# A change to a kernel

A Trainium2 kernel in raw Bass. Each change is traced through the code before it is run; then its result is given, and at the end why.

## The inputs

From the reference program:

~~~python
kernel_name = 'mk_decoder_postln_d1_seqx_r4_4ad5f7'
~~~

The reference program's inputs, by name, type and shape:

~~~text
x: float32 [16, 256, 256]
ctx_1024: float32 [16, 77, 256]
mask_BxSxS2_if1: int32 [16, 256, 77]
L0_attn_Wq: float32 [256, 1024]
L0_attn_Wk: float32 [256, 1024]
L0_attn_Wv: float32 [256, 1024]
L0_attn_Wo: float32 [1024, 256]
L0_attn_Wa: float32 [256, 16]
L0_attn_ba: float32 [16]
L0_xattn_Wq: float32 [256, 256]
L0_xattn_bq: float32 [256]
L0_xattn_Wk: float32 [256, 256]
L0_xattn_bk: float32 [256]
L0_xattn_Wv: float32 [256, 256]
L0_xattn_bv: float32 [256]
L0_xattn_Wo: float32 [256, 256]
L0_xattn_bo: float32 [256]
L0_ffn_router_w: float32 [8, 256]
L0_ffn_gate_w: float32 [8, 256, 512]
L0_ffn_gate_b: float32 [8, 512]
L0_ffn_up_w: float32 [8, 256, 512]
L0_ffn_up_b: float32 [8, 512]
L0_ffn_down_w: float32 [8, 512, 256]
L0_ffn_down_b: float32 [8, 256]
~~~

## The kernel

This version passes the check below. Parts that the changes do not touch are left out, as marked.

~~~python
from contextlib import ExitStack
import concourse.bass as bass
from concourse import mybir
F32 = mybir.dt.float32
F32R = mybir.dt.float32r
BF16 = mybir.dt.bfloat16
I32 = mybir.dt.int32
U32 = mybir.dt.uint32
ALU = mybir.AluOpType
ACT = mybir.ActivationFunctionType
AX = mybir.AxisListType
P = 128
LN_EPS = 1e-5
META = 4
class Shapes:
    def __init__(self, x, wq, ctx, gate_w):
        self.counted = []
        self.B, self.N, self.D = x.shape
        self.NB = self.N // P
        self.KC = self.D // P
        self.H = 16
        self.DH = wq.shape[1] // self.H
        self.PAIRS = self.H // 2
        self.S2 = ctx.shape[1]
        self.E, _, self.FF = gate_w.shape
    def semaphore(self, nc, name):
        self.counted.append(nc.alloc_semaphore(name))
# ... lines 28 to 32 left out
class CrossInputs:
# ... lines 34 to 39 left out
        def sb(name, shape, dt=F32):
            return ctx.enter_context(nc.sbuf_tensor(name, shape, dt))
# ... lines 42 to 62 left out
    def turn(self, pe, n, bank):
# ... lines 64 to 73 left out
        else:
            for k in range(KC):
                for half in range(2):
                    j = 2 * (n - 5) + half
                    rows, first = self.block_rows(j), (2 * k + half) * P
                    mm = pe.transpose(bank[:, first:first + rows], self.ctx_rows[0:rows, j, k * P:(k + 1) * P],
                                      ident[0:rows, 0:rows])
        return mm
    def keep(self, act, n, bank):
# ... lines 83 to 87 left out
        first = 2 * (n - 5) * P
        rows = P + self.block_rows(2 * (n - 5) + 1)
        return act.copy(self.ctxT[:, :, first:first + rows], bank.rearrange("p (k n) -> p k n", k=KC)[:, :, 0:rows])
    def load(self, sp, part):
        ctx_in, mask, wq, bq, wk, bk, wv, bv, wo, bo, router_w = self.sources
        KC, D, FULL, LEFT, loaded = self.KC, self.D, self.FULL, self.LEFT, self.loaded
        STRIPS = P // 32
        if part == 0:
            for rows, b_in in ((self.bv_rows, bv), (self.bo_rows, bo)):
                sp.dma_start(rows[:], b_in.rearrange("(a n) -> a n", a=1).to_broadcast([P, D])).then_inc(self.bias_loaded, 16)
            for n, w in enumerate((wq, wk, wv)):
                sp.dma_start(self.w_raw[n][:], w.rearrange("(k p) n -> p k n", p=P)).then_inc(loaded, 16)
            return
        if part == 1:
            ctx_flat = ctx_in.rearrange("b s d -> (b s) d")
            sp.dma_start(self.ctx_rows[:, 0:FULL, :], ctx_flat[0:FULL * P, :].rearrange("(j p) d -> p j d", p=P)).then_inc(loaded, 16)
            sp.dma_start(self.ctx_rows[0:LEFT, FULL, :], ctx_flat[FULL * P:self.ROWS, :]).then_inc(loaded, 16)
            sp.dma_start(self.mask_in[:], mask.rearrange("b (k p) s -> b p k s", p=P)[0]).then_inc(self.mask_loaded, 16)
            return
        wo_slots = self.w_raw[3][:].rearrange("p k (r t x) -> p k r t x", r=STRIPS, t=KC)
        wo_heads = wo.rearrange("(k p) (t r x) -> p k r t x", p=P, t=KC, r=STRIPS)
        for t in range(KC):
            for k in range(KC):
                sp.dma_start(wo_slots[:, k, :, t, :], wo_heads[:, k, :, t, :]).then_inc(loaded, 16)
        sp.dma_start(self.rw_rows[:], router_w).then_inc(loaded, 16)
        for col, b_in in ((self.bq_col, bq), (self.bk_col, bk)):
            sp.dma_start(col[:], b_in.rearrange("(k p) -> p k", p=P), allow_slow_non_contiguous=True).then_inc(loaded, 16)
def linear_attention(nc, sh, cross, x, wq, wk, wv, wo, wa, ba, x1_dram, x1_bo_dram):
    B, N, D, H, DH, NB, KC, PAIRS = sh.B, sh.N, sh.D, sh.H, sh.DH, sh.NB, sh.KC, sh.PAIRS
    PW = H * DH
    HALF = PW // 2
    HEADS_HALF = HALF // DH
# ... lines 120 to 125 stand in the diff
            return ctx.enter_context(nc.sbuf_tensor(name, shape, dt))
        def ps(name, shape, dt=F32):
            return ctx.enter_context(nc.psum_tensor(name, shape, dt))
        def sem(name):
            return sh.semaphore(nc, name)
        w_raw = [sb(f"a_w_raw{n}", [P, KC, PW]) for n in range(2)]
        w_hi = [sb(f"a_w_hi{n}", [P, KC, PW], F32R) for n in range(3)]
        w_lo = [sb(f"a_w_lo{n}", [P, KC, PW], F32R) for n in range(3)]
        wo_hi, wo_lo = sb("a_wo_hi", [P, PAIRS, D], F32R), sb("a_wo_lo", [P, PAIRS, D], F32R)
        wa_raw = sb("a_wa_raw", [P, KC, H])
# ... lines 136 to 142 stand in the diff
        cT = sb("a_cT", [H, N])
        c_col = [sb(f"a_c_col{n}", [P, NB, H]) for n in range(2)]
        c_rows = [sb(f"a_c_rows{n}", [P, 2, N]) for n in range(ROWS_AHEAD)]
        c_dram = nc.dram_tensor("a_c_scratch", [B, H, N], F32).ap()
        qk_exp, qk_relu = sb("a_qk_exp", [P, 2, N]), sb("a_qk_relu", [P, 2, N])
        qk = [sb(f"a_qk{g}", [P, 2, N]) for g in range(PAIRS)]
# ... lines 149 to 155 stand in the diff
        stats, mv = sb("a_stats", [P, NB, 6]), sb("a_mv", [P, NB, 2])
        ln_var, rstd = sb("a_ln_var", [P, NB]), sb("a_rstd", [P, NB])
        eps_col, den_eps = sb("a_eps_col", [P, 1]), sb("a_den_eps", [P, 1])
        x1, x1_bo = sb("a_x1", [P, NB, D]), sb("a_x1_bo", [P, NB, D])
        ps_mix = ps("a_ps_mix", [P, 512])
        ps_qk = ps("a_ps_qk", [P, 2, N])
        ps_zc = ps("a_ps_zc", [P, 512])
        ps_s = [ps(f"a_ps_s{h}", [P, 512]) for h in range(2)]
        ps_o = [ps(f"a_ps_o{n}", [P, 2, N]) for n in range(2)]
        ps_y = ps("a_ps_y", [P, NB, D])
        c_view = ps_zc[:, N:N + NB * H].rearrange("p (b h) -> p b h", b=NB)
        zT_view = ps_zc[0:H, 0:N]
        ident_ready, consts_ready = sem("a_ident_ready"), sem("a_consts_ready")
        consts_step = sem("a_consts_step")
        raw_loaded = [sem(f"a_raw_loaded{n}") for n in range(4)]
        small_loaded = sem("a_small_loaded")
        w_hi_done, w_lo_done = sem("a_w_hi_done"), sem("a_w_lo_done")
        wa_hi_done, wa_lo_done = sem("a_wa_hi_done"), sem("a_wa_lo_done")
        x_in_loaded, x_res_loaded, x1_stored = sem("a_x_in_loaded"), sem("a_x_res_loaded"), cross.x1_stored
        cross_turned, cross_kept, halves_step = sem("a_cross_turned"), sem("a_cross_kept"), sem("a_halves_step")
        pool_turns, vec_turns = sem("a_pool_turns"), sem("a_vec_turns")
        xT_made, x_hi_done, x_lo_done = sem("a_xT_made"), sem("a_x_hi_done"), sem("a_x_lo_done")
# ... lines 178 to 183 stand in the diff
        s_made = sem("a_s_made")
        decay_exp = [sem(f"a_decay_exp{h}") for h in range(2)]
        decay_masked = [sem(f"a_decay_masked{h}") for h in range(2)]
        probs_done = [sem(f"a_probs_done{h}") for h in range(2)]
        keys_summed, o_made, ln_done, rden_done = (
            sem("a_keys_summed"), sem("a_o_made"), sem("a_ln_done"), sem("a_rden_done"))
        oT_done, oT_hi_done, oT_lo_done, y_added = (
            sem("a_oT_done"), sem("a_oT_hi_done"), sem("a_oT_lo_done"), sem("a_y_added"))
        resid_done, ln_step, var_ready, rstd_step, x1_ready, x1_bo_ready = (
            sem("a_resid_done"), sem("a_ln_step"), sem("a_var_ready"), sem("a_rstd_step"), sem("a_x1_ready"), sem("a_x1_bo_ready"))
        block = ctx.enter_context(nc.Block())
        x_rows = x.rearrange("b (k p) d -> b p k d", p=P)
        x1_rows = x1_dram.rearrange("b (k p) d -> b p k d", p=P)
        x1_bo_rows = x1_bo_dram.rearrange("b (k p) d -> b p k d", p=P)
        def raw_view(n):
            return w_raw[n % 2][:] if n < 3 else w_raw[n % 2][:].rearrange("p k (g n) -> p (k g) n", n=D)
        w_parts = [(w_hi[n], w_lo[n]) for n in range(3)] + [(wo_hi, wo_lo)]
        flat_qk = ps_qk[:].rearrange("p a n -> p (a n)")
        flat_o = [t[:].rearrange("p a n -> p (a n)") for t in ps_o]
        banks = [ps_mix[:], flat_qk, ps_zc[:], ps_s[0][:], ps_s[1][:], flat_o[0], flat_o[1]]
        EARLY_TURNS = 4
        def has(b, ahead):
            return not isinstance(b, int) or 0 <= b + ahead < B
        def all_sequences(eng, sequence):
            for b in range(B):
                sequence(b, b % 2)
        def back(b, par, g, steps):
            return (b, par, g - steps) if g >= steps else (b - 1, 1 - par, g - steps + PAIRS)
        def projected_before(b, g):
            return (b + 1, g - 1) if g else (b, PAIRS - 1)
        def exists(b, g, steps):
            return g >= steps or has(b, -1)
        @block.sync
        def _(sp):
            sp.dma_start(x_in[:], x_rows[0]).then_inc(x_in_loaded, 16)
            sp.dma_start(wa_raw[:], wa.rearrange("(k p) h -> p k h", p=P)).then_inc(small_loaded, 16)
            sp.dma_start(ba_col[:], ba.rearrange("(h a) -> h a", a=1)).then_inc(small_loaded, 16)
            for n, w in enumerate((wq, wk, wv, wo)):
                if n >= 2:
                    sp.wait_ge(w_lo_done, n - 1)
                sp.dma_start(raw_view(n), w.rearrange("(k p) n -> p k n", p=P)).then_inc(raw_loaded[n], 16)
            def load_x(b):
                sp.wait_ge(xT_made, b)
                sp.dma_start(x_in[:], x_rows[b]).then_inc(x_in_loaded, 16)
            def load_residual(b):
                sp.wait_ge(resid_done, b)
                sp.dma_start(x_res[:], x_rows[b]).then_inc(x_res_loaded, 16)
            def store_x1(b):
                sp.wait_ge(x1_ready, b + 1)
                sp.dma_start(x1_rows[b], x1[:]).then_inc(x1_stored, 16)
                sp.wait_ge(x1_bo_ready, b + 1)
                sp.dma_start(x1_bo_rows[b], x1_bo[:]).then_inc(x1_stored, 16)
# ... lines 236 to 243 stand in the diff
                    sp.wait_ge(decay_exp[1], n - ROWS_AHEAD + 1)
                two_rows = c_dram[b, 2 * g:2 * g + 2, :].rearrange("(a h) n -> a (h n)", a=1)
                sp.dma_start(c_rows[n % ROWS_AHEAD][:].rearrange("p h n -> p (h n)"), two_rows.to_broadcast([P, 2 * N]))\
# ... lines 247 to 260 stand in the diff
                        load_residual(b)
                    if g == 4 and b + 1 < B:
                        store_c(b + 1)
                    if g == 6 and b >= 1:
                        store_x1(b - 1)
                    if (b, g) == (cross.LOAD_PARTS, 7):
                        sp.wait_ge(x1_stored, 32)
                        sp.dma_start(cross.x_first[:], x1_rows[0]).then_inc(cross.first_loaded, 16)
# ... lines 269 to 276 stand in the diff
        @block.gpsimd
        def _(pool):
            pool.memset(ident[:], 0.0).then_inc(consts_step, 1)
            pool.wait_ge(consts_step, 1)
            pool.affine_select(out=ident[:], in_=ident[:], compare_op=ALU.not_equal, fill=1.0, base=0,
                               pattern=[[-1, P]], channel_multiplier=1).then_inc(ident_ready, 1)
            pool.memset(ones[:], 1.0).then_inc(consts_step, 1)
            pool.memset(scan_ones[:], 1.0).then_inc(consts_step, 1)
            pool.memset(eps_col[:], LN_EPS).then_inc(consts_step, 1)
            pool.wait_ge(consts_step, 4)
            pool.memset(den_eps[:], EPS).then_inc(consts_ready, 1)
            def mask_decay(b, g):
                for h in range(2):
                    pool.wait_ge(decay_exp[h], b * PAIRS + g + 1)
                    pool.sem_inc(pool_turns, 1)
                    d = decay[h][:, :].rearrange("p (t i) -> p t i", i=P)[:, 0:3:2, :]
                    pool.affine_select(out=d, in_=d, compare_op=ALU.is_ge, fill=0.0, base=0,
                                       pattern=[[0, 2], [1, P]], channel_multiplier=-1)\
                        .then_inc(decay_masked[h], 1)
            def sum_keys(b, g):
                for h in range(2):
                    pool.wait_ge(probs_done[h], b * PAIRS + g + 1)
                pool.sem_inc(pool_turns, 1)
                pool.tensor_tensor(key_sum[:], probs[:, :, P:N], probs[:, :, N:TRI], ALU.add).then_inc(keys_summed, 1)
            def low_oT(b, g):
                pool.wait_ge(oT_hi_done, b * PAIRS + g + 1)
                pool.sem_inc(pool_turns, 1)
# ... lines 304 to 323 left out
        def _(act):
# ... lines 325 to 331 left out
            def exp_qk(b, g):
                act.wait_ge(qk_made, b * PAIRS + g + 1)
                act.wait_ge(qk_done, b * PAIRS + g)
                act.activation(qk_exp[:], ps_qk[:], ACT.Exp)
                act.activation(qk_relu[:], ps_qk[:], ACT.Relu).then_inc(qk_kept, 1)
            def log_decay(b):
                act.wait_ge(z_kept, b + 1)
                act.activation(z_exp[:], z_sb[:], ACT.Exp, scale=-1.0).then_inc(z_exp_done, 1)
                act.wait_ge(z_exp_done, b + 1)
                act.wait_ge(c_summed, b)
                act.activation(decT[:], z_exp[:], ACT.Ln, bias=1.0).then_inc(dec_done, 1)
            def keep_v(b, par, half, blk):
                act.wait_ge(v_made, b * VU + half * NB + blk + 1)
                if not isinstance(b, int) or b >= 2:
                    act.wait_ge(o_made, (b - 1) * PAIRS)
                act.copy(values[par][:, blk, half * HEADS_HALF:(half + 1) * HEADS_HALF, :],
                         ps_mix[:].rearrange("p (h d) -> p h d", d=DH)).then_inc(v_done, 1)
            def exp_decay(b, par, g):
                n = b * PAIRS + g
                rows, c_now = c_rows[n % ROWS_AHEAD], c_col[par]
                act.wait_ge(c_kept, b + 1)
                act.wait_ge(rows_loaded[n % ROWS_AHEAD], 16 * (n // ROWS_AHEAD + 1))
                for h in range(2):
                    act.wait_ge(probs_done[h], n)
                    head = 2 * g + h
                    act.activation(decay[h][:, 0:N], rows[:, h, :], ACT.Exp,
                                   bias=c_now[:, 0, head:head + 1], scale=-1.0)
                    act.activation(decay[h][:, N:TRI], rows[:, h, P:N], ACT.Exp,
                                   bias=c_now[:, 1, head:head + 1], scale=-1.0).then_inc(decay_exp[h], 1)
# ... lines 361 to 371 stand in the diff
                    act.wait_ge(y_added, b * PAIRS + g - 1)
                act.copy(oT_hi[g % 2][:], oT[g % 2][:]).then_inc(oT_hi_done, 1)
            def root(b):
                act.wait_ge(var_ready, b + 1)
                act.activation(ln_var[:], mv[:, :, 1], ACT.Ln, bias=eps_col[:]).then_inc(rstd_step, 1)
                act.wait_ge(rstd_step, 2 * b + 1)
                act.activation(rstd[:], ln_var[:], ACT.Exp, scale=-0.5).then_inc(rstd_step, 1)
            def sequence(b, par):
                for g in range(PAIRS):
                    exp_decay(b, par, g)
                    if g == 2 and has(b, 1):
                        log_decay(b + 1)
                    if g == 3 and has(b, -1):
                        root(b - 1)
                    if has(b, 1):
                        if g in (1, 2):
                            keep_v(b + 1, 1 - par, g - 1, 0)
                    if exists(b, g, 2):
                        before, _, pair = back(b, par, g, 2)
                        high_oT(before, pair)
                    if exists(b, g, 1):
                        before, _, pair = back(b, par, g, 1)
                        invert_den(before, pair)
                    if has(b, 1):
                        exp_qk(b + 1, g)
                        if g in (1, 2):
                            keep_v(b + 1, 1 - par, g - 1, 1)
# ... lines 399 to 428 left out
        def _(vec):
# ... lines 430 to 435 left out
                vec.tensor_tensor(xT_lo[:], ps_mix[:].rearrange("p (k n) -> p k n", k=KC), xT_hi[:].bitcast(F32),
                                  ALU.subtract).then_inc(x_lo_done, 1)
            def keep_z(b):
                vec.wait_ge(z_made, b + 1)
                vec.tensor_scalar(z_sb[:], zT_view, ba_shift[:, 0:1], Z_FLOOR, ALU.add, ALU.max).then_inc(z_kept, 1)
            def sum_decay(b):
                vec.wait_ge(dec_done, b + 1)
                vec.wait_ge(c_turned, b)
                vec.wait_ge(c_stored, 16 * b)
                vec.tensor_tensor_scan(cT[:], scan_ones[:], decT[:], 0.0, ALU.mult, ALU.add).then_inc(c_summed, 1)
            def keep_c(b, par):
                vec.wait_ge(c_turned, b + 1)
                if b >= 2:
                    vec.wait_ge(decay_exp[1], (b - 1) * PAIRS)
                vec.tensor_copy(c_col[par][:], c_view).then_inc(c_kept, 1)
            def finish_qk(b, g):
                vec.wait_ge(qk_kept, b * PAIRS + g + 1)
                if not isinstance(b, int) or b:
                    vec.wait_ge(s_made, (b - 1) * PAIRS + g + 1)
                vec.scalar_tensor_tensor(qk[g][:], qk_exp[:], 1.0, qk_relu[:], ALU.min, ALU.add).then_inc(qk_done, 1)
            def weigh(b, g):
                vec.wait_ge(s_made, b * PAIRS + g + 1)
                vec.wait_ge(o_made, b * PAIRS + g)
                for h in range(2):
                    vec.wait_ge(decay_masked[h], b * PAIRS + g + 1)
                    vec.tensor_tensor(probs[:, h, :], ps_s[h][:, 0:TRI], decay[h][:], ALU.mult)\
# ... lines 462 to 468 stand in the diff
            def add_residual(b):
                vec.wait_ge(y_added, (b + 1) * PAIRS)
                vec.wait_ge(x_res_loaded, 16 * (b + 1))
                vec.wait_ge(x1_ready, b)
                vec.tensor_tensor(resid[:], ps_y[:], x_res[:], ALU.add).then_inc(resid_done, 1)
                vec.wait_ge(resid_done, b + 1)
                for blk in range(NB):
                    vec.bn_stats(stats[:, blk, :], resid[:, blk, :]).then_inc(ln_step, 1)
                vec.wait_ge(ln_step, NB * b + NB)
                vec.sem_inc(vec_turns, 1)
                for blk in range(NB):
                    last = vec.bn_aggr(mv[:, blk, :], stats[:, blk, :])
                last.then_inc(var_ready, 1)
            def scale_x1(b):
                vec.wait_ge(rstd_step, 2 * b + 2)
                vec.wait_ge(x1_stored, 32 * b)
                for blk in range(NB):
                    last = vec.tensor_scalar(x1[:, blk, :], resid[:, blk, :], mv[:, blk, 0:1], rstd[:, blk:blk + 1],
                                             ALU.subtract, ALU.mult)
                last.then_inc(x1_ready, 1)
                vec.wait_ge(x1_ready, b + 1)
                if isinstance(b, int) and b == 0:
                    vec.wait_ge(cross.bias_loaded, 32)
                vec.tensor_tensor(x1_bo[:], x1[:], cross.bo_rows[:].unsqueeze(1).to_broadcast([P, NB, D]), ALU.add)\
                    .then_inc(x1_bo_ready, 1)
            def sequence(b, par):
                for g in range(PAIRS):
                    if g == 1 and has(b, 1):
                        keep_z(b + 1)
                    if g == 4 and has(b, 1):
# ... lines 499 to 509 stand in the diff
                    if g == 4 and has(b, -1):
                        scale_x1(b - 1)
                if has(b, 2):
                    x_lo(b + 2)
            low_weights(0)
            vec.wait_ge(wa_hi_done, 1)
            vec.tensor_tensor(wa_lo[:], wa_raw[:], wa_hi[:].bitcast(F32), ALU.subtract).then_inc(wa_lo_done, 1)
            vec.tensor_scalar(ba_shift[:], ba_col[:], DECAY_SHIFT, None, ALU.add).then_inc(wa_lo_done, 1)
            low_weights(1)
            x_lo(0)
            keep_z(0)
            vec.wait_ge(consts_ready, 1)
            for g in range(PAIRS - 1):
                finish_qk(0, g)
                if g in (0, 1):
                    low_weights(2 + g)
                if g == 2:
                    sum_decay(0)
                if g == 5:
                    keep_c(0, 0)
            x_lo(1)
            all_sequences(vec, sequence)
            normalise(B - 1, PAIRS - 2)
            normalise(B - 1, PAIRS - 1)
            add_residual(B - 1)
            scale_x1(B - 1)
# ... lines 536 to 543 left out
        def _(pe):
# ... lines 545 to 550 left out
            def turn_x(b):
                pe.wait_ge(x_in_loaded, 16 * (b + 1))
                pe.wait_ge(v_done, VU * b)
                for k in range(KC):
                    for blk in range(NB):
                        mm = pe.transpose(ps_mix[:, k * N + blk * P:k * N + (blk + 1) * P],
# ... lines 557 to 572 left out
            def turn_c(b):
                pe.wait_ge(c_summed, b + 1)
                for blk in range(NB):
                    mm = pe.transpose(c_view[:, blk, :], cT[:, blk * P:(blk + 1) * P], ident[0:H, 0:H])
                mm.then_inc(c_turned, 1)
            def project_v(b, half, blk):
                if (half, blk) == (0, 0):
                    pe.wait_ge(x_lo_done, b + 1)
                pe.wait_ge(v_done, VU * b + half * NB + blk)
                rows, cols = slice(blk * P, (blk + 1) * P), slice(half * HALF, (half + 1) * HALF)
                split_product(ps_mix[:], [
                    ((xT_hi[:, k, rows], xT_lo[:, k, rows]), (w_hi[2][:, k, cols], w_lo[2][:, k, cols]))
                    for k in range(KC)]).then_inc(v_made, 1)
            def score(b, g):
                pe.wait_ge(qk_done, b * PAIRS + g + 1)
                for h in range(2):
                    pe.wait_ge(probs_done[h], b * PAIRS + g)
                for out, j, i in ((slice(0, N), slice(0, P), slice(0, N)), (slice(N, TRI), slice(P, N), slice(P, N))):
                    for h in range(2):
                        rows = slice(h * DH, (h + 1) * DH)
                        mm = pe.matmul(ps_s[h][:, out], qk[g][rows, 1, j], qk[g][rows, 0, i], start=True, stop=True)
                mm.then_inc(s_made, 1)
            def weighted_values(b, par, g):
                n = b * PAIRS + g
                pe.wait_ge(v_done, VU * (b + 1))
                if exists(b, g, 2):
                    pe.wait_ge(oT_done, n - 1)
                for h in range(2):
                    pe.wait_ge(probs_done[h], n + 1)
                out = [ps_o[g % 2][h * DH:(h + 1) * DH, :, :] for h in range(2)]
                for j, keys, cols in ((0, slice(0, N), slice(0, N)), (1, slice(N, TRI), slice(P, N))):
# ... lines 604 to 614 stand in the diff
                    pe.wait_ge(resid_done, b)
                pe.wait_ge(oT_lo_done, b * PAIRS + g + 1)
                for blk in range(NB):
                    rows = slice(blk * P, (blk + 1) * P)
                    for n, (l, r) in enumerate(((oT_hi[g % 2], wo_hi), (oT_hi[g % 2], wo_lo), (oT_lo[g % 2], wo_hi))):
                        mm = pe.matmul(ps_y[:, blk, :], l[:, rows], r[:, g, :], start=(g == 0 and blk == 0 and n == 0),
                                       stop=(g == PAIRS - 1 and n == 2), skip_group_check=True)
                mm.then_inc(y_added, 1)
            def sequence(b, par):
                for g in range(PAIRS):
                    score(b, g)
                    if has(b, 1) and g in (1, 2):
                        project_v(b + 1, g - 1, 0)
                    if exists(b, g, 1):
                        weighted_values(*back(b, par, g, 1))
                    if exists(b, g, 3):
                        before, _, pair = back(b, par, g, 3)
                        add_y(before, pair)
                    if has(b, 1):
                        project_qk(b + 1, g)
                        if g == 0:
                            project_z(b + 1)
                        if g in (1, 2):
                            project_v(b + 1, g - 1, 1)
                        if g == 5:
                            turn_c(b + 1)
                if has(b, 2):
# ... lines 642 to 671 left out
def cross_attention(nc, sh, cross, x1_dram, x1_bo_dram, mask, x2_dram, sum_dram, logits_all):
    B, N, D, H, NB, KC, S2, E = sh.B, sh.N, sh.D, sh.H, sh.NB, sh.KC, sh.S2, sh.E
    DK = D // H
# ... lines 675 to 678 left out
    PAD = 80
    HH = H // 2
# ... lines 681 to 683 left out
    CHUNKS = H * PAD // P
# ... lines 685 to 689 left out
    with ExitStack() as ctx:
        def sb(name, shape, dt=F32):
            return ctx.enter_context(nc.sbuf_tensor(name, shape, dt))
        def ps(name, shape, dt=F32):
            return ctx.enter_context(nc.psum_tensor(name, shape, dt))
        def sem(name):
            return sh.semaphore(nc, name)
# ... lines 697 to 707 left out
        xT, qT = sb("b_xT", [P, KC, N]), sb("b_qT", [P, KC, N])
        probs = [[sb(f"b_probs{n}_{blk}", [P, H, PAD]) for blk in range(NB)] for n in range(2)]
        top, den, rden = ([[sb(f"b_{x}{n}_{blk}", [P, H]) for blk in range(NB)] for n in range(2)]
                          for x in ("top", "den", "rden"))
        pT = [sb(f"b_pT{n}", [P, CHUNKS, N]) for n in range(2)]
        oT = sb("b_oT", [P, 2, N])
# ... lines 714 to 717 left out
        x2, x2T = sb("b_x2", [P, NB, D]), sb("b_x2T", [P, KC, N])
# ... lines 719 to 722 left out
        ps_m = ps("b_ps_m", [P, 2, N])
        ps_o = ps("b_ps_o", [P, 2, N])
        ps_lg = ps_m[:, 0, 0:NB * E].rearrange("p (n e) -> p n e", n=NB)
        mask_loaded = cross.mask_loaded
        k_banks = [t[:].rearrange("p a n -> p (a n)") for t in (ps_o, ps_m)]
# ... lines 728 to 741 left out
        exp_done, den_done, rden_done, p_normed = sem("b_exp_done"), sem("b_den_done"), sem("b_rden_done"), sem("b_p_normed")
# ... lines 743 to 749 left out
        x2_rows = x2_dram[0:B * N, 0:D].rearrange("(b k p) d -> b p k d", b=B, p=P)
        sum_rows = sum_dram[0:B * N, :].rearrange("(b k p) d -> b p k d", b=B, p=P)
# ... lines 752 to 762 left out
        def has(b, ahead):
            return not isinstance(b, int) or 0 <= b + ahead < B
# ... lines 765 to 773 left out
        def _(sp):
            def load_x(b):
                if not isinstance(b, int) or b > 1:
                    sp.wait_ge(xT_made, b)
                sp.dma_start(x_in[:], x1_rows[b]).then_inc(x_in_loaded, 16)
# ... lines 779 to 803 left out
            load_x(1)
# ... lines 805 to 809 left out
            for n in range(B * N, x2_dram.shape[0], P):
# ... lines 811 to 817 left out
            load_x(2)
# ... lines 819 to 822 left out
            def sequence(b, par, turn):
                if has(b, 2) and has(b, -1):
                    load_k(b + 2, par)
                    load_x(b + 2)
# ... lines 827 to 836 left out
            sp.wait_ge(spare_stored, 32 * ((x2_dram.shape[0] - B * N) // P))
            sp.wait_ge(x2_stored, 32 * B)
        @block.gpsimd
        def _(pool):
# ... lines 841 to 846 left out
            def over_keys(cols):
                return cols[:].unsqueeze(2).to_broadcast([P, H, S2])
            def shift(b, par, blk):
                pool.wait_ge(top_done, unit(b, blk) + 1)
                p = probs[par][blk][:, :, 0:S2]
                pool.tensor_tensor(p, p, over_keys(top[par][blk]), ALU.subtract).then_inc(shifted, 1)
            def weigh(b, par, blk):
                pool.wait_ge(rden_done, unit(b, blk) + 1)
                p = probs[par][blk][:, :, 0:S2]
                pool.tensor_tensor(p, p, over_keys(rden[par][blk]), ALU.mult).then_inc(p_normed, 1)
# ... lines 857 to 865 left out
            for blk in range(NB):
                pool.memset(probs[0][blk][:], 0.0).then_inc(probs_cleared, 1)
# ... lines 868 to 873 left out
            for blk in range(NB):
                pool.memset(probs[1][blk][:], 0.0).then_inc(probs_cleared, 1)
# ... lines 876 to 878 left out
        def _(act):
            def keep_k(n):
# ... lines 881 to 883 left out
                for side in range(HT):
                    ins = act.activation(k_all[:, t, c * SEQS:(c + 1) * SEQS, side, :], k_cols, ACT.Identity,
                                         bias=bk_masked[:, side, t:t + 1], scale=pair_mask[:, side:side + 1])
# ... lines 887 to 892 left out
            def keep_q(b):
# ... lines 894 to 896 left out
                for t in range(KC):
                    ins = act.activation(qT[:, t, :], ps_m[:, t, :], ACT.Identity, bias=bq_col[:, t:t + 1])
                ins.then_inc(q_kept, 1)
            def exponentials(b, par, blk):
                act.wait_ge(shifted, unit(b, blk) + 1)
                p = probs[par][blk][:, :, 0:S2]
                act.activation(p, p, ACT.Exp).then_inc(exp_done, 1)
# ... lines 904 to 912 left out
            def keep_oT(b):
# ... lines 914 to 916 left out
                act.copy(oT[:], ps_o[:]).then_inc(oT_kept, 1)
            def normalise(b):
                act.wait_ge(var_ready, b + 1)
                act.activation(ln_var[:], mv[:, :, 1], ACT.Ln, bias=eps_col[:]).then_inc(rstd_step, 1)
                act.wait_ge(rstd_step, 4 * b + 1)
                act.activation(rstd[:], ln_var[:], ACT.Exp, scale=-0.5).then_inc(rstd_step, 1)
                act.wait_ge(rstd_step, 4 * b + 2)
                act.activation(minus_rstd[:], rstd[:], ACT.Copy, scale=-1.0).then_inc(rstd_step, 1)
                act.wait_ge(rstd_step, 4 * b + 3)
                for blk in range(NB):
                    ins = act.activation(shift[:, blk:blk + 1], mv[:, blk, 0:1], ACT.Copy, scale=minus_rstd[:, blk:blk + 1])
# ... lines 928 to 932 left out
                for blk in range(NB):
                    ins = act.activation(x2[:, blk, :], resid[:, blk, :], ACT.Identity, bias=shift[:, blk:blk + 1],
                                         scale=rstd[:, blk:blk + 1])
# ... lines 936 to 988 left out
        def _(vec):
# ... lines 990 to 1008 left out
            def keep_scores(b, par, blk):
# ... lines 1010 to 1016 left out
                for r in range(TILES):
                    ins = vec.scalar_tensor_tensor(
                        probs[par][blk][:, SLOTS * r:SLOTS * (r + 1), 0:S2],
# ... lines 1020 to 1023 left out
                vec.tensor_reduce(top[par][blk][:], probs[par][blk][:, :, 0:S2], AX.X, ALU.max).then_inc(top_done, 1)
            def sums(b, par, blk):
                n = unit(b, blk)
                vec.wait_ge(exp_done, n + 1)
                vec.tensor_reduce(den[par][blk][:], probs[par][blk][:, :, 0:S2], AX.X, ALU.add).then_inc(den_done, 1)
                vec.wait_ge(den_done, n + 1)
                vec.reciprocal(rden[par][blk][:], den[par][blk][:]).then_inc(rden_done, 1)
            def add_residual(b):
# ... lines 1032 to 1035 left out
                vec.tensor_tensor(resid[:], ps_o[:], x_bo[:], ALU.add).then_inc(y_kept, 1)
# ... lines 1037 to 1075 left out
        def _(pe):
# ... lines 1077 to 1139 left out
            def turn_probs(b, par, blk, groups):
# ... lines 1141 to 1144 left out
                flat = probs[par][blk][:].rearrange("p h k -> p (h k)")
# ... lines 1146 to 1152 left out
            def weigh_values(b, par, turn):
# ... lines 1154 to 1157 left out
                for t in range(2):
                    if t:
                        pe.wait_ge(pT_kept, NG * unit(b, NB))
                    for i in range(3):
                        for side in range(2):
                            mm = pe.matmul(ps_o[side * VC:(side + 1) * VC, t, :], v_now[par][:, t, 3 * side + i, :],
                                           pT[par][:, 5 * t + 2 * side + i, :], start=(i == 0), stop=(i == 2))
                mm.then_inc(o_made, 1)
            def project_o(b):
                pe.wait_ge(oT_kept, b + 1)
                for blk in range(NB):
                    for t in range(2):
                        mm = pe.matmul(ps_o[:, blk, :], oT[:, t, blk * P:(blk + 1) * P], woT[:, t, :], start=(t == 0), stop=(t == 1))
# ... lines 1171 to 1234 left out
class Plan:
    def __init__(self, sh):
        self.T, self.HALF = 512, 256
        self.SHIFT = self.T.bit_length() - 1
        self.TOKENS = sh.B * sh.N
# ... lines 1240 to 1266 left out
def route_tokens(nc, sh, plan, logits, slot_col, slot_row, counts, x2_dram, expert_of, tile_table):
    E, D = sh.E, sh.D
    NBK, T, HALF, BIGS, TILES = plan.BLOCKS, plan.T, plan.HALF, plan.BIGS, plan.TILES
    with ExitStack() as ctx:
        def sb(name, shape, dt=F32):
            return ctx.enter_context(nc.sbuf_tensor(name, shape, dt))
        def sem(name):
            return sh.semaphore(nc, name)
        shifted, probs, rest = sb("r_shifted", [P, NBK, E]), sb("r_probs", [P, NBK, E]), sb("r_rest", [P, NBK, E])
# ... lines 1276 to 1280 left out
        order = sb("r_order", [P, E])
# ... lines 1282 to 1285 left out
        before, ones = sb("r_before", [P, P], BF16), sb("r_ones", [P, P], BF16)
# ... lines 1287 to 1313 left out
        def _(pool):
# ... lines 1315 to 1320 left out
            pool.memset(ones[:], 1.0).then_inc(consts_step, 1)
# ... lines 1322 to 1327 left out
            pool.affine_select(out=before[:], in_=ones[:], compare_op=ALU.is_gt, fill=0.0, base=0,
                               pattern=[[1, P]], channel_multiplier=-1).then_inc(consts_ready, 1)
        @block.scalar
        def _(act):
# ... lines 1332 to 1335 left out
            act.activation(probs[:], shifted[:], ACT.Exp).then_inc(exp_done, 1)
# ... lines 1337 to 1341 left out
        def _(pe):
# ... lines 1343 to 1345 left out
            pe.matmul(ps_rank[:, 1, :], ones[:], by_expert, start=True, stop=True).then_inc(ranked, 1)
            pe.matmul(ps_rank[:, 0, :], before[:], by_expert, start=True, stop=True).then_inc(ranked, 1)
        @block.vector
        def _(vec):
# ... lines 1350 to 1361 left out
            link(vec.tensor_reduce(col[:], probs[:], AX.X, ALU.add))
            link(vec.reciprocal(rcol[:], col[:]))
            link(vec.tensor_tensor(probs[:], probs[:], over(rcol[:]), ALU.mult))
            vec.wait_ge(floats_ready, 2)
            for k, pool_of in ((0, probs), (1, rest)):
# ... lines 1367 to 1371 left out
                if k == 0:
                    vec.tensor_scalar(meta[:, :, 2], col[:], -1.0, float(E), ALU.mult, ALU.add)
                    link(vec.scalar_tensor_tensor(rest[:], picked[:, 0, :, :], -2.0, probs[:], ALU.mult, ALU.add))
# ... lines 1375 to 1433 left out
def run_experts(nc, sh, plan, ident, x2_dram, slot_col, slot_row, counts, expert_of, tile_table, gate_w, gate_b, up_w, up_b, down_w, down_b, sum_dram):
    E, D, FF, KC = sh.E, sh.D, sh.FF, sh.KC
    T, BIGS, TILES = plan.T, plan.BIGS, plan.TILES
    blocks, first_block = plan.blocks, plan.first_block
    TB, FC = T // P, FF // P
    NBK, COLS = plan.BLOCKS, plan.COLS
    HOT = 8
    BATCHES = 2 * NBK // HOT
    with ExitStack() as ctx:
        def sb(name, shape, dt=F32):
            return ctx.enter_context(nc.sbuf_tensor(name, shape, dt))
        def ps(name, shape, dt=F32):
            return ctx.enter_context(nc.psum_tensor(name, shape, dt))
        def sem(name):
            return sh.semaphore(nc, name)
# ... lines 1449 to 1456 left out
        bias = [sb(f"e_bias{n}", [P, 2, FC]) for n in range(2)]
# ... lines 1458 to 1501 left out
        def has(t, ahead):
            return not isinstance(t, int) or 0 <= t + ahead < TILES
# ... lines 1504 to 1506 left out
        def _(sp):
# ... lines 1508 to 1510 left out
            def experts(t, first, count, loads):
                sp.dma_start(where[0:1, 0:count], tile_table[0:1, bass.ds(t + first, count)]).then_inc(where_loaded, 16)
# ... lines 1513 to 1522 left out
            def load_biases(e, t, par):
# ... lines 1524 to 1526 left out
                sp.dma_start(bias[par][:], bias_table[:, :, bass.ds(e, 1), :].rearrange("p n a f -> p n (a f)"))\
# ... lines 1528 to 1588 left out
        def _(act):
# ... lines 1590 to 1605 left out
            def tile(t, par, turn):
                rows = blocks(t) * P
                def gates(f):
# ... lines 1609 to 1611 left out
                    act.activation(gate[n][:, 0:rows], ps_g[n][:, 0:rows], ACT.Silu, bias=bias[par][:, 0, f:f + 1]).then_inc(gate_done[n], 1)
# ... lines 1613 to 1617 left out
                def scale_y(blk):
                    act.wait_ge(y_kept[blk % 2], rounds(t - 1) + blk // 2 + 1)
                    act.activation(y_out[1 - par][:, blk, :], y_out[1 - par][:, blk, :], ACT.Copy,
                                   scale=share[1 - par][:, blk:blk + 1]).then_inc(y_scaled, 1)
# ... lines 1622 to 1645 left out
            for i in range(BATCHES):
                first = i % (BATCHES // 2) * HOT
# ... lines 1648 to 1650 left out
                for j in range(HOT):
                    ins = act.activation(col_hot[i % 2][:, j, :], col_is[i % 2][:, j, :], ACT.Copy, scale=number[:, first + j:first + j + 1])
# ... lines 1653 to 1659 left out
            for blk in range(blocks(last)):
                act.wait_ge(y_kept[blk % 2], rounds(last) + blk // 2 + 1)
                act.activation(y_out[last % 2][:, blk, :], y_out[last % 2][:, blk, :], ACT.Copy,
                               scale=share[last % 2][:, blk:blk + 1]).then_inc(y_scaled, 1)
        @block.vector
        def _(vec):
# ... lines 1666 to 1703 left out
            def tile(t, par, turn):
                rows = blocks(t) * P
                def hidden(f):
# ... lines 1707 to 1710 left out
                    vec.scalar_tensor_tensor(hid[f][:, 0:rows], ps_u[n][:, 0:rows], bias[par][:, 1, f:f + 1], gate[n][:, 0:rows],
# ... lines 1712 to 1733 left out
            for i in range(BATCHES):
                k, first = i // (BATCHES // 2), i % (BATCHES // 2) * HOT
                if i >= 2:
                    vec.wait_ge(hot_used, i - 1)
                vec.tensor_tensor(col_is[i % 2][:], count[:, 0:COLS].unsqueeze(1).to_broadcast([P, HOT, COLS]),
                                  slot_col[:, k, first:first + HOT].unsqueeze(2).to_broadcast([P, HOT, COLS]), ALU.is_equal)\
                    .then_inc(hot_marked, 1)
                vec.tensor_tensor(row_hot[i % 2][:], count[:].unsqueeze(1).to_broadcast([P, HOT, P]),
                                  slot_row[:, k, first:first + HOT].unsqueeze(2).to_broadcast([P, HOT, P]), ALU.is_equal)\
# ... lines 1743 to 1759 left out
        def _(pe):
# ... lines 1761 to 1770 left out
            def gate_up(t, par, f):
# ... lines 1772 to 1774 left out
                for out, first in ((ps_g[n], 0), (ps_u[n], FF)):
                    cols = slice(first + f * P, first + (f + 1) * P)
# ... lines 1777 to 1813 left out
def combine(nc, sh, plan, sum_dram, out):
    D, NBK = sh.D, plan.BLOCKS
# ... lines 1816 to 1819 left out
    with ExitStack() as ctx:
        def sb(name, shape, dt=F32):
            return ctx.enter_context(nc.sbuf_tensor(name, shape, dt))
        def sem(name):
            return sh.semaphore(nc, name)
# ... lines 1825 to 1829 left out
        eps_ready, counted, var_ready, ln_done, rstd_ready, shift_ready = (
# ... lines 1831 to 1872 left out
        def _(act):
            act.preload_act_table_set("natural_log_exp_and_others")
            act.wait_ge(eps_ready, 1)
            def root(i):
                act.wait_ge(var_ready, i + 1)
                act.activation(ln_var[:, cols(i)], mv[:, cols(i), 1], ACT.Ln, bias=eps_col[:]).then_inc(ln_done, 1)
                act.wait_ge(ln_done, i + 1)
                act.activation(rstd[:, cols(i)], ln_var[:, cols(i)], ACT.Exp, scale=-0.5).then_inc(rstd_ready, 1)
            def normalise(i):
                act.wait_ge(shift_ready, i + 1)
                for j in ON_ACT:
                    n = i * G + j
                    ins = act.activation(rows[i][:, j, :], rows[i][:, j, :], ACT.Identity, bias=shift[:, n:n + 1], scale=rstd[:, n:n + 1])
# ... lines 1886 to 1909 left out
        def sb(name, shape, dt=F32):
            return ctx.enter_context(nc.sbuf_tensor(name, shape, dt))
# ... lines 1912 to 1942 left out
~~~

## The check

Each version is built for the chip and then run in the instruction-level simulator with its race detector on. The run must end, and the outputs must be finite and agree with the reference within bounds. A version can fail by a data race, a semaphore race, a deadlock, NaN or inf, wrong values, a read of memory that it has not written, or a refusal by the build. The simulator fills memory that was never written with NaN and refuses most reads of bytes that still belong to an earlier tile. The race detector takes semaphore waits and drains, with what follows from them, as order. Queue order serves between TensorE's matmuls and transposes, except in the row-tile case below; on another engine it does not order a compute instruction's write after an earlier compute instruction's read, whatever the distance. It also counts as data races, when nothing orders them, two engines on one PSUM bank and 32-partition quadrant, reads included; two matmuls from different row tiles of one tiling mode into one bank and quadrant; and two Pool instructions in which different Q7 cores both read or both write the same 16 partitions, the cores being counted from each operand's start partition. A wait on an engine's compute instruction covers its earlier compute instructions. Most reads of SBUF or PSUM bytes last written under another tensor's name are refused, padding included.

## Change 1, to the kernel above

~~~diff
--- before.py
+++ after.py
@@ -120,6 +120,7 @@
     VU = 2 * NB
     TRI = N + P
     ROWS_AHEAD = 4
+    DENS = P // 4
     DECAY_SHIFT, EPS, Z_FLOOR = 2.0, 1e-6, -80.0
     with ExitStack() as ctx:
         def sb(name, shape, dt=F32):
@@ -136,7 +137,7 @@
         wa_hi, wa_lo = sb("a_wa_hi", [P, KC, H], F32R), sb("a_wa_lo", [P, KC, H], F32R)
         ba_col, ba_shift = sb("a_ba_col", [H, 1]), sb("a_ba_shift", [H, 1])
         ident = cross.ident
-        ones, scan_ones = sb("a_ones", [P, DH]), sb("a_scan_ones", [H, N])
+        ones, scan_ones = sb("a_ones", [P, DENS]), sb("a_scan_ones", [H, N])
         x_in, x_res = sb("a_x_in", [P, NB, D]), sb("a_x_res", [P, NB, D])
         xT_hi, xT_lo = sb("a_xT_hi", [P, KC, N], F32R), sb("a_xT_lo", [P, KC, N], F32R)
         z_sb, z_exp, decT = sb("a_z", [H, N]), sb("a_z_exp", [H, N]), sb("a_decT", [H, N])
@@ -149,7 +150,8 @@
         values = [sb(f"a_values{n}", [P, NB, H, DH]) for n in range(2)]
         decay = [sb(f"a_decay{h}", [P, TRI]) for h in range(2)]
         probs, key_sum = sb("a_probs", [P, 2, TRI]), sb("a_key_sum", [P, 2, P])
-        ln_den, rden = sb("a_ln_den", [P, N]), [sb(f"a_rden{n}", [P, N]) for n in range(2)]
+        ln_den, rden_row = sb("a_ln_den", [P, P]), [sb(f"a_rden_row{n}", [P, P]) for n in range(2)]
+        rden = [sb(f"a_rden{n}", [P, N]) for n in range(2)]
         oT = [sb(f"a_oT{n}", [P, N]) for n in range(2)]
         oT_hi, oT_lo = ([sb(f"a_oT_{x}{n}", [P, NB * P], F32R) for n in range(2)] for x in ("hi", "lo"))
         resid = sb("a_resid", [P, NB, D])
@@ -178,6 +180,7 @@
         z_made, z_kept, z_exp_done, dec_done = sem("a_z_made"), sem("a_z_kept"), sem("a_z_exp_done"), sem("a_dec_done")
         c_summed, c_stored = sem("a_c_summed"), sem("a_c_stored")
         c_turned, c_kept = sem("a_c_turned"), sem("a_c_kept")
+        rden_spread = [sem(f"a_rden_spread{n}") for n in range(2)]
         rows_loaded = [sem(f"a_rows_loaded{n}") for n in range(ROWS_AHEAD)]
         qk_made, qk_kept, qk_done = sem("a_qk_made"), sem("a_qk_kept"), sem("a_qk_done")
         v_made, v_done = sem("a_v_made"), sem("a_v_done")
@@ -236,8 +239,17 @@
             def store_c(b):
                 sp.wait_ge(c_summed, b + 1)
                 sp.dma_start(c_dram[b], cT[:]).then_inc(c_stored, 16)
-            def spread_c(b, g):
-                n = b * PAIRS + g
+            def spread_den(n):
+                sp.wait_ge(rden_done, n + 1)
+                if n >= 2:
+                    sp.wait_ge(oT_done, n - 1)
+                for t in range(4):
+                    h, half = t // 2, t % 2
+                    for first in range(h * DH, (h + 1) * DH, DENS):
+                        sp.dma_start(rden[n % 2][first:first + DENS, half * P:(half + 1) * P],
+                                     rden_row[n % 2][t * DENS:(t + 1) * DENS, :]).then_inc(rden_spread[n % 2], 16)
+            def spread_c(n):
+                b, g = n // PAIRS, n % PAIRS
                 if g == 0:
                     sp.wait_ge(c_stored, 16 * (b + 1))
                 if n >= ROWS_AHEAD:
@@ -247,14 +259,14 @@
                     .then_inc(rows_loaded[n % ROWS_AHEAD], 16)
             def sequence(b):
                 for g in range(PAIRS):
-                    ahead = b * PAIRS + g + ROWS_AHEAD - 1
-                    if g and ahead < B * PAIRS:
-                        spread_c(ahead // PAIRS, ahead % PAIRS)
-                    if g == 0:
-                        if b + 2 < B:
-                            load_x(b + 2)
-                        if ahead < B * PAIRS:
-                            spread_c(ahead // PAIRS, ahead % PAIRS)
+                    n = b * PAIRS + g
+                    spread_den(n)
+                    if g == 5 and b + 1 < B:
+                        spread_c(n + ROWS_AHEAD - 1)
+                    if g != 4 and n + ROWS_AHEAD < B * PAIRS:
+                        spread_c(n + ROWS_AHEAD)
+                    if g == 0 and b + 2 < B:
+                        load_x(b + 2)
                     if g == 1 and b < cross.LOAD_PARTS:
                         cross.load(sp, b)
                     if g == 3 and b >= 1:
@@ -269,8 +281,8 @@
             load_x(1)
             load_residual(0)
             store_c(0)
-            for g in range(ROWS_AHEAD - 1):
-                spread_c(0, g)
+            for n in range(ROWS_AHEAD):
+                spread_c(n)
             for b in range(B):
                 sequence(b)
             store_x1(B - 1)
@@ -361,11 +373,11 @@
             def invert_den(b, g):
                 n = b * PAIRS + g
                 act.wait_ge(o_made, n + 1)
-                act.activation(ln_den[:], ps_o[g % 2][:, 1, :], ACT.Ln, bias=den_eps[:]).then_inc(ln_done, 1)
+                act.activation(ln_den[:], ps_o[g % 2][:, 1, 0:P], ACT.Ln, bias=den_eps[:]).then_inc(ln_done, 1)
                 act.wait_ge(ln_done, n + 1)
                 if exists(b, g, 2):
                     act.wait_ge(oT_done, n - 1)
-                act.activation(rden[g % 2][:], ln_den[:], ACT.Exp, scale=-1.0).then_inc(rden_done, 1)
+                act.activation(rden_row[g % 2][:], ln_den[:], ACT.Exp, scale=-1.0).then_inc(rden_done, 1)
             def high_oT(b, g):
                 act.wait_ge(oT_done, b * PAIRS + g + 1)
                 if exists(b, g, 2):
@@ -462,7 +474,7 @@
                         .then_inc(probs_done[h], 1)
             def normalise(b, g):
                 n = b * PAIRS + g
-                vec.wait_ge(rden_done, n + 1)
+                vec.wait_ge(rden_spread[g % 2], 128 * (n // 2 + 1))
                 if exists(b, g, 2):
                     vec.wait_ge(oT_lo_done, n - 1)
                 vec.tensor_tensor(oT[g % 2][:], ps_o[g % 2][:, 0, :], rden[g % 2][:], ALU.mult).then_inc(oT_done, 1)
@@ -499,11 +511,11 @@
                         sum_decay(b + 1)
                     if g == 7 and has(b, 1):
                         keep_c(b + 1, 1 - par)
+                    if g == 0 or has(b, 1):
+                        finish_qk(*projected_before(b, g))
                     if exists(b, g, 2):
                         before, _, pair = back(b, par, g, 2)
                         normalise(before, pair)
-                    if g == 0 or has(b, 1):
-                        finish_qk(*projected_before(b, g))
                     weigh(b, g)
                     if g == 2 and has(b, -1):
                         add_residual(b - 1)
@@ -604,11 +616,11 @@
                     for h in range(2):
                         pe.matmul(out[h][:, 0, cols], values[par][:, j, 2 * g + h, :], probs[:, h, keys],
                                   start=(j == 0), stop=(j == 1), skip_group_check=True)
-                for h in range(2):
-                    pe.matmul(out[h][:, 1, 0:P], ones[:], probs[:, h, 0:P], start=True, stop=True)
+                dens = [ps_o[g % 2][t * DENS:(t + 1) * DENS, 1, 0:P] for t in range(4)]
                 pe.wait_ge(keys_summed, n + 1)
                 for h in range(2):
-                    mm = pe.matmul(out[h][:, 1, P:N], ones[:], key_sum[:, h, :], start=True, stop=True)
+                    pe.matmul(dens[2 * h], ones[:], probs[:, h, 0:P], start=True, stop=True, tile_position=(0, 2 * h * DENS))
+                    mm = pe.matmul(dens[2 * h + 1], ones[:], key_sum[:, h, :], start=True, stop=True, tile_position=(0, (2 * h + 1) * DENS))
                 mm.then_inc(o_made, 1)
             def add_y(b, g):
                 if g == 0:
~~~

### Trace

1. Hunks in order.
   - `DENS = P // 4` = 32 is new, and `ones` shrinks from [128, DH] to [128, 32].
   - `ln_den` becomes [128, 128], `rden_row` (two [128, 128] tiles) is new, and `rden` stays two [128, N].
   - `rden_spread` adds two semaphores.
   - `spread_den(n)` adds eight SP DMAs per pair, and `spread_c` now takes n.
   - The SP `sequence` is reordered, with c_rows loaded four ahead instead of three. The prologue spreads 0..3.
   - `invert_den` handles 128 columns and writes `rden_row`.
   - `normalise` waits on `rden_spread[g % 2]`.
   - `finish_qk` moves ahead of `normalise` on Vector.
   - PE writes four 32-partition denominator blocks into `ps_o[g % 2][:, 1, 0:P]`.

2. Shapes. `ps_mix` viewed as `"p (k n)"` with 512 columns, together with the pair layout, gives N = 256, NB = 2, KC = 2, PAIRS = 8, DH = 64 and TRI = 384. The four blocks therefore start at partitions 0, 32, 64 and 96 with 32 rows each, covering all 128. `ln_den`'s read of `ps_o[g % 2][:, 1, 0:P]` finds every row written. Columns P:N of half 1 have no printed reader left in this path.

3. Are the new matmuls legal? The stationary `ones[:]` is [128, 32], so M = 32; `tile_position=(0, 2*h*DENS)` gives columns 0 and 64, and the other gives 32 and 96. Each equals the output's start partition, which is what the Trainium skill's TensorE page requires of a column tile (32j). Row tile is 0 for all of them with K = 128, so no two different row tiles meet in one bank and quadrant.

4. Does `start=True` spoil the value sums? Values occupy half 0 of the same 2 KiB bank. Their j=0 and j=1 matmuls are all issued before the denominators, and PE matmuls complete in program order. Clearing bits afterwards leaves data alone, per the PSUM page, and nothing accumulates onto half 0 afterwards until the next group's own start. The two denominators of one head lie in different quadrants and each is a single matmul.

5. Values through the spread. Block t = 2h + half holds head h's sum for queries of that half: `probs[:, h, 0:P]` for half 0, `key_sum[:, h, :]` for half 1. In `spread_den`, t=0 goes to partitions 0 and 32, columns 0:128; t=1 to the same partitions, columns 128:256; t=2 and t=3 to partitions 64 and 96. Every 32x128 piece of `rden` is written exactly once, with rows identical within a block. The old [128, 256] contents are reproduced.

6. Is the count right? Eight DMAs of 16 give 128 per pair. n=0 waits 128 on slot 0, n=1 128 on slot 1, n=2 256 on slot 0, n=9 640 on slot 1. Can a later pair fill an earlier count? `spread_den(n+2)` waits `oT_done` at n+1, so normalise(n) has already passed its wait. Eight transfers share the semaphore but the wait asks for the full sum, so partial increments cannot satisfy it.

7. Buffer reuse.
   - `rden[n % 2]` is overwritten after `sp.wait_ge(oT_done, n - 1)`, meaning normalise(n-2) has read it.
   - `rden_row[g % 2]` is overwritten after ACT's `oT_done` wait for n-1; that normalise had waited for the DMAs that read the row.
   - Is `ln_den`, single-buffered, overwritten while the prior Exp reads it? In ACT iteration m, `high_oT(m-2)` waits `oT_done` m-1 before `invert_den(m-1)`. That completion follows the DMAs, which follow `rden_done` m-1 of the prior Exp. Ordered.
   - `ps_o`: PE's return to a bank waits `oT_done` n-1, which lies after both the Ln and the multiply. Vector's read begins after the spread, hence after Ln, so ACT and Vector do not meet in the bank.

8. c_rows prefetch. `spread_c(n+4)` waits `decay_exp[1]` at n+1, after exp_decay(n)'s last read of that slot. Coverage: prologue 0..3; n=0..3 give 4..7; n=4 gives none; n=5 gives 8 and 9; n=6 gives 10, n=7 gives 11, n=8 gives 12. In the last sequence g=0..3 give the last four and the bounds stop the rest. `spread_c(8)` waits `c_stored` 32, and `store_c(1)` was issued at g=4, so no wait precedes its store.

9. Can SP now block itself? `spread_den(n)` needs ACT iteration n+1, which needs rows for n+1, issued by SP iteration n-2 at the latest. It also needs `high_oT(n-1)`, hence spread n-1, already issued. With spreads through n issued, Vector can finish iteration n+2. Checked against these later waits at g of sequence b:
   - `load_x(b+2)` at g=0 needs the x turn from the end of sequence b-1.
   - `load_residual(b)` at g=3 needs add_residual(b-1) at Vector g=2, whose `add_y(8b-1)` needs spread 8b-1.
   - `store_c(b+1)` at g=4 needs `sum_decay` of Vector iteration g=4.
   - `store_x1(b-1)` at g=6 needs `scale_x1` at g=4.
   All lie within reach. For the tail, pairs 6 and 7 of the last sequence are spread in SP iterations 6 and 7. The ACT tail is not printed.

10. `finish_qk` moved first. At Vector iteration n it needs `exp_qk` from ACT iteration n-1, which needs at most normalise(n-3) and `finish_qk` of Vector iteration n-1. No cycle forms. Does some wait on `qk_done` formerly also cover normalise? Readers of `oT` wait `oT_done`, directly or through `oT_hi_done`, `normalise` itself still waits `oT_lo_done` n-1, and PE's bank reuse waits `oT_done`, so no such dependence shows. `finish_qk`'s `s_made` guard stays.

11. Remaining items. `key_sum` and `probs` reuse hangs on `o_made`, still on the last PE matmul, after both. SBUF grows by 1024 - 512 - 128 = 384 bytes per partition, plus two semaphores; the whole kernel's semaphore total cannot be formed from the printed lines. The cross-attention turns that consume SP's parts at g=1 are not fully printed; SP now reaches those loads about two iterations later.

12. No fault emerges. The riskiest new access is the DMA write of `rden` beside Vector's read, closed by `sp.wait_ge(oT_done, n - 1)` in one direction and `128 * (n // 2 + 1)` in the other. Residual doubt rests on a hang through unprinted consumers of SP's later loads, or a builder limit. The forecast is that the version passes.

Verdict before the run: it passes the check (chance of passing: 83 in 100).

### Result

The version passed the check. It also gave the right result on a Trainium2 chip.

## Why change 1 passed

A near version failed with a data race:

~~~text
RaceCondition: Single-core race (core 0)
READ(a_c_scratch) without proper synchronization with prior op WRITE(a_c_scratch) that updates a_c_stored to 32, but this READ only waited on a_c_stored >= 16. Both are SDMA packets (numbered per (queue, engine) ring, over the whole run, in the order their producers registered them): prior is packets on HWDGE queue of SP (qSPDynamicHW) engines 0,1,2,3,4,5,6,7,8,9,10,11,12,13,14,15 (#64 on engine 0); current is packets on HWDGE queue of SP (qSPDynamicHW) engines 0,1,2,3,4,5,6,7,8,9,10,11,12,13,14,15 (#73 on engine 0): the two DMAs spray these bytes over their engines differently (or the simulat [cut]
[cut]
~~~

From that version to this one:

~~~diff
--- before.py
+++ after.py
@@ -262,5 +262,7 @@
                     n = b * PAIRS + g
                     spread_den(n)
-                    if n + ROWS_AHEAD < B * PAIRS and g != 4:
+                    if g == 5 and b + 1 < B:
+                        spread_c(n + ROWS_AHEAD - 1)
+                    if g != 4 and n + ROWS_AHEAD < B * PAIRS:
                         spread_c(n + ROWS_AHEAD)
                     if g == 0 and b + 2 < B:
@@ -272,6 +274,4 @@
                     if g == 4 and b + 1 < B:
                         store_c(b + 1)
-                    if g == 5 and b + 1 < B:
-                        spread_c(n + ROWS_AHEAD - 1)
                     if g == 6 and b >= 1:
                         store_x1(b - 1)
~~~

The easiest place to break is the reordered prefetch. Only `if g == 0:` in `spread_c` waits `sp.wait_ge(c_stored, 16 * (b + 1))`; the other seven pairs of a sequence rely on that wait having been executed earlier by SP.

At b = 0, g = 5, n = 5, the passing version calls `spread_c(n + ROWS_AHEAD - 1)` = `spread_c(8)` first. That waits `c_stored` 32, so `spread_c(9)`, called next, also reads `c_dram[1]` after the store has landed.

The near version called `spread_c(n + ROWS_AHEAD)` = `spread_c(9)` first. Its g is 1, so SP had waited only 16, for sequence 0, although `store_c(1)` had been issued at g = 4. That fits the message: a read of `a_c_scratch` waited on 16 while the write updates `a_c_stored` to 32. The message does not name the pair, but `spread_c(9)` is the only read of `c_dram` that SP issues between `store_c(1)` and the wait for 32.

The Trainium skill's DMA page gives the rule: two DMAs on one queue are not ordered, and the issuer must wait on the first one's completion semaphore.

The new denominator path holds by `vec.wait_ge(rden_spread[g % 2], 128 * (n // 2 + 1))` and `sp.wait_ge(oT_done, n - 1)`. Its 32-row blocks start at partitions 0, 32, 64 and 96, matching `tile_position`.

The trace in hindsight. The forecast was right. Steps 3 to 7 decided the denominator path: eight DMAs of 16 make 128 per pair, and both reuse directions are closed. Step 8 listed "n=5 gives 8 and 9" and found the wait for 32 on `spread_c(8)`, but did not say that `spread_c(9)` has no `c_stored` wait of its own and depends on following it; that is the near version's fault, absent here. Step 12 therefore named a different riskiest access. The run settles step 12's doubts about a hang and a builder limit, and step 11's about the semaphore total. Steps 9 and 11 touched left-out lines: the ACT tail and the consumers of the later cross loads.

To carry over. When a prefetch is moved ahead and only the first load of a group waits for the DRAM store, check the issue order at the group boundary: every other load of that group must come after that wait on the same issuing engine.
